# A change to a kernel

A Trainium2 kernel in Tile. Each change is traced through the code before it is run; then its result is given, and at the end why.

## The kernel

This version passes the check below. Parts that the changes do not touch are left out, as marked.

~~~python
from contextlib import ExitStack
import concourse.bass as bass
import concourse.tile as tile
from concourse import mybir
from concourse._compat import with_exitstack
from concourse.masks import make_identity
F32 = mybir.dt.float32
I32 = mybir.dt.int32
BF16 = mybir.dt.bfloat16
F16 = mybir.dt.float16
AF = mybir.ActivationFunctionType
ALU = mybir.AluOpType
AX = mybir.AxisListType
ET = mybir.EngineType
PSUM = bass.MemoryType.PSUM
P = 128
F = 64
T3 = 3 * F
D = 4
G0 = 480
BIG = 4.0e6
J = 8
CH = P * J
W = 128
EPS = 1e-5
MARGIN = 64
# ... lines 27 to 29 left out
IN_RANGE = "a node index, a flag, or the number of windows between two node indices"
def edge_groups(n_edges):
    out, e = [], 0
    while e < n_edges or len(out) % J:
        n = min(2 * P, n_edges - e)
        assert n % 2 == 0
        out += [(e, n // 2), (e + n // 2, n // 2)]
        e += n
    return out
def static_windows(n_nodes, n_edges):
    last = -(-n_nodes // P) * P - 1
    out = []
    for e, n in edge_groups(n_edges):
        lo = e * n_nodes // n_edges - MARGIN
        hi = (e + n) * n_nodes // n_edges + MARGIN
        lo, hi = min(max(lo, 0), last), min(max(hi, 0), last)
        if n < P:
            hi = last
        out.append((lo // P, hi // P - lo // P + 1))
    return out
class Net:
    def __init__(self, tc, aps, n_edges):
        self.tc, self.nc = tc, tc.nc
        self.x, self.src, self.dst, self.att, self.ea, self.wts, self.wbd, self.cols, self.rows, self.wins, self.edst, self.esrc, self.out = aps
        self.E = n_edges
        self.N = self.x.shape[0]
        self.NB = -(-self.N // P)
        self.NP = self.NB * P
        self.NG = self.src.shape[1]
        self.NCH = self.NG // J
        self.full = self.N // P
        self.tail = self.N - self.full * P
    def constants(self, const):
        nc = self.nc
        NG = self.NG
        self.srci = const.tile([P, NG], I32, name="srci")
        nc.sync.dma_start(self.srci, self.src)
        self.wt = const.tile([F, 11, F], F32, name="wt")
        nc.sync.dma_start(self.wt, self.wts)
        self.wb = const.tile([P, P], F32, name="wb")
        nc.scalar.dma_start(self.wb, self.wbd)
        self.col = const.tile([P, 8], F32, name="col")
        nc.sync.dma_start(self.col, self.cols)
        self.row = const.tile([P, 4, F], F32, name="row")
        nc.scalar.dma_start(self.row, self.rows)
        self.ident = const.tile([P, P], F32, name="ident")
        make_identity(nc, self.ident)
        self.i64 = self.ident[0:F, 0:F]
        self.identb = const.tile([P, P], BF16, name="identb")
        nc.vector.tensor_copy(self.identb, self.ident)
        self.bad = const.tile([P, 4], F32, name="bad")
        nc.vector.memset(self.bad, 0.0)
        iota_i = const.tile([P, 4 * P], I32, name="iota_i")
        nc.gpsimd.iota(iota_i, pattern=[[1, 4 * P]], base=0, channel_multiplier=0)
        self.iota = const.tile([P, 3 * P], F32, name="iota")
        nc.vector.tensor_copy(self.iota, iota_i[:, 0 : 3 * P])
        self.ramp = {}
        for n in (2, 3):
            w = -(-n * P // 6) * 2
            ramp = const.tile([P, 3, w + 2], F16, name=f"ramp{n}")
            for r in range(3):
                nc.vector.tensor_copy(ramp[:, r, 0:w], iota_i[:, r * w : (r + 1) * w])
            self.ramp[n] = ramp[:, :, 0:w]
        self.line = const.tile([P, 4 * P], F16, name="line")
        nc.vector.tensor_copy(self.line, iota_i)
        self.drel = const.tile([P, NG], F32, name="drel")
        self.epst = const.tile([P, 1], F32, name="epst")
        nc.vector.memset(self.epst, EPS)
        self.w1 = const.tile([P, F], F32, name="w1")
        self.w2 = const.tile([P, F], F32, name="w2")
# ... lines 100 to 102 left out
        self.wlr2 = const.tile([F, 2 * F], F32, name="wlr2")
        nc.vector.tensor_copy(self.wlr2, self.wt[:, WL2 : WR2 + 1, :].rearrange("p a f -> p (a f)"))
    def check_windows(self, prep):
        nc = self.nc
        NG = self.NG
        dsti = prep.tile([P, NG], I32, name="dsti")
        nc.scalar.dma_start(dsti, self.dst)
        wn = prep.tile([P, 2, NG], F32, name="wn")
        nc.sync.dma_start(wn, self.wins)
        nc.vector.tensor_copy(self.drel, dsti)
        nc.vector.tensor_tensor(self.drel, self.drel, wn[:, 0, :], ALU.subtract)
        over = prep.tile([P, NG], F32, name="over")
        nc.vector.tensor_tensor(over, self.drel, wn[:, 1, :], ALU.is_ge)
        under = prep.tile([P, NG], F32, name="under")
        nc.vector.tensor_single_scalar(under, self.drel, 0.0, ALU.is_lt)
        nc.vector.tensor_tensor(over, over, under, ALU.max)
        nc.vector.tensor_reduce(self.bad[:, 0:1], over, AX.X, ALU.max)
    def verdict(self, pool, psum):
        nc = self.nc
        part = pool.tile([P, 1], F32, name="part")
        nc.vector.tensor_reduce(part, self.bad, AX.X, ALU.max)
        pt = psum.tile([1, P], F32, name="pt")
        nc.tensor.transpose(pt[0:1, :], part, self.ident)
        worst = pool.tile([1, 1], F32, name="worst")
        nc.vector.tensor_reduce(worst, pt[0:1, :], AX.X, ALU.max)
        badi = pool.tile([1, 1], I32, name="badi")
        nc.vector.tensor_single_scalar(badi, worst, 0.0, ALU.is_gt)
        return self.nc.values_load(
            badi[0:1, 0:1], min_val=0, max_val=1, skip_runtime_bounds_check_because=IN_RANGE
        )
    def row_bias(self, r, nb):
        return self.row[:, r, :][:, None, :].to_broadcast([P, nb, F])
    def affine(self, scale, bias, mean, var, gamma, beta):
        nc = self.nc
        nc.scalar.activation(scale, var, AF.Sqrt, bias=self.epst[0 : scale.shape[0], :])
        nc.vector.reciprocal(scale, scale)
        nc.vector.tensor_tensor(scale, scale, gamma, ALU.mult)
        nc.vector.tensor_tensor(bias, mean, scale, ALU.mult)
        nc.vector.tensor_tensor(bias, beta, bias, ALU.subtract)
    def edge_bn(self, pool, stats, n_stats):
        nc = self.nc
        col = self.col
        mv = pool.tile([P, 2], F32, name="mvh")
        nc.vector.bn_aggr(mv, stats[:, 0:n_stats, :].rearrange("p a b -> p (a b)"))
        mo = pool.tile([P, 2], F32, name="mo")
        nc.sync.dma_start(mo[0:F, :], mv[F:P, :])
        nc.scalar.dma_start(mo[F:P, :], mv[0:F, :])
        half = pool.tile([P, 3], F32, name="half")
        nc.vector.tensor_tensor(half[:, 0:2], mv, mo, ALU.add)
        nc.vector.tensor_single_scalar(half[:, 0:2], half[:, 0:2], 0.5, ALU.mult)
        nc.vector.tensor_tensor(half[:, 2:3], mv[:, 0:1], half[:, 0:1], ALU.subtract)
        nc.vector.tensor_tensor(half[:, 2:3], half[:, 2:3], half[:, 2:3], ALU.mult)
        nc.vector.tensor_tensor(half[:, 1:2], half[:, 1:2], half[:, 2:3], ALU.add)
        sb = pool.tile([P, 2], F32, name="sb")
        self.affine(sb[:, 0:1], sb[:, 1:2], half[:, 0:1], half[:, 1:2], col[:, G1 : G1 + 1], col[:, BE1 : BE1 + 1])
        return sb
    def tail_stats(self, stats, n_stats, h):
        for q in range(J // 2):
            n = edge_groups(self.E)[(self.NCH - 1) * J + 2 * q][1]
            if n:
                self.nc.vector.bn_stats(stats[:, n_stats, :], h[:, q * P : q * P + n])
                n_stats += 1
        return n_stats
def together(main, n_main, side, n_side, start=0):
    made = 0
    for i, _ in enumerate(main):
        want = n_side * max(0, i + 1 - start) // max(1, n_main - start)
        while made < want and next(side, None) is None:
            made += 1
    for _ in side:
        pass
@with_exitstack
def fast(ctx: ExitStack, net: Net):
    tc, nc = net.tc, net.nc
    N, NB, NP, NG, NCH, E = net.N, net.NB, net.NP, net.NG, net.NCH, net.E
    wt, col, ident, i64, row = net.wt, net.col, net.ident, net.i64, net.row
    wins = static_windows(N, E)
    bmax = max(b0 + n - 1 for b0, n in wins[:G0])
    dmin = min(b0 for b0, _ in wins[G0:])
    HB = NB // 2
    assert NB % 2 == 0 and G0 % J == 0 and dmin <= bmax + 1
    keep = ctx.enter_context(tc.tile_pool(name="keep", bufs=1))
    psum = ctx.enter_context(tc.tile_pool(name="psum", bufs=1, space=PSUM))
    dram = ctx.enter_context(tc.tile_pool(name="dram", bufs=1, space=bass.MemoryType.DRAM))
    node = ctx.enter_context(tc.tile_pool(name="node", bufs=3))
    X = keep.tile([P, NB, F], F32, name="X")
# ... lines 189 to 193 left out
    rdeg = keep.tile([P, NB], F32, name="rdeg")
    dinv = keep.tile([P, NB], F32, name="dinv")
    dinv2 = keep.tile([P, NB], F32, name="dinv2")
    t_adj = dram.tile([NB - dmin, P, NB * P], BF16, name="t_adj")
    def split(parts, t, rest):
        hi, mid, lo = parts
        nc.scalar.copy(hi, t)
        nc.vector.tensor_tensor(rest, t, hi, ALU.subtract)
        nc.scalar.copy(mid, rest)
        nc.vector.tensor_tensor(lo, rest, mid, ALU.subtract)
    def thirds(t):
        return [t[..., i * F : (i + 1) * F] for i in range(3)]
    def gather_pass(work, n_groups, message, done, m=T3, close=None, closed=()):
        first, last = {}, {}
        for g, (b0, n) in enumerate(wins[:n_groups]):
            for b in range(b0, b0 + n):
                first.setdefault(b, g)
                last[b] = g
        ps = {}
        msg = None
        for g, (b0, n) in enumerate(wins[:n_groups]):
            c, j = divmod(g, J)
            if j == 0:
                msg = message(c)
            oh = work.tile([P, 3 * P + 6], BF16, name="oh", bufs=8)
            ramp = net.ramp[max(n, 2)]
            nc.vector.tensor_scalar(
                oh[:, 0 : 3 * ramp.shape[2]], ramp, net.drel[:, g : g + 1], None, ALU.is_equal
            )
            for b in range(b0, b0 + n):
                if first[b] == g:
                    ps[b] = psum.tile([P, T3 + 1], F32, name="ps", tag="agg", bufs=3)
                nc.tensor.matmul(
                    ps[b][:, 0:m], oh[:, (b - b0) * P : (b - b0 + 1) * P], msg[:, j, 0:m],
                    start=first[b] == g, stop=last[b] == g and b not in closed,
                )
            for b in range(b0, b0 + n):
                if last[b] == g:
                    if b in closed:
                        close(b, ps[b], False)
                    done(b, ps.pop(b))
            if j == J - 1:
                yield
    def hybrid_pass(work, adj, t, xs, done, loops):
        def close(b, ps, start):
            left = (NB if b >= dmin else 0) + (1 if loops else 0)
            for h in range(2 if b >= dmin else 0):
                at = adj.tile([P, HB, P], BF16, name="at")
# ... lines 242 to 244 left out
                for s in range(HB):
                    left -= 1
                    nc.tensor.matmul(ps[:, 0:T3], at[:, s, :], xs[:, h * HB + s, :], start=start, stop=left == 0)
                    start = False
            if loops:
                nc.tensor.matmul(ps[:, 0:T3], net.identb, xs[:, b, :], start=start, stop=True)
        def dense():
            for b in range(bmax + 1, NB):
                ps = psum.tile([P, T3], F32, name="pd", tag="blk", bufs=2)
                close(b, ps, True)
                done(b, ps)
                yield
        closed = range(0 if loops else dmin, NB)
        sums = gather_pass(work, G0, gathered(work, t), done, close=close, closed=closed)
        together(sums, G0 // J, dense(), NB - 1 - bmax)
    def summed(ps):
        r = node.tile([P, F], F32, name="sum3")
        nc.vector.tensor_reduce(r, ps[:, 0:T3].rearrange("p (t f) -> p f t", t=3), AX.X, ALU.add)
        return r
    def rows_of(table, out, g):
        nc.gpsimd.indirect_dma_start(
            out=out,
            out_offset=None,
            in_=table,
            in_offset=bass.IndirectOffsetOnAxis(ap=net.srci[:, g : g + 1], axis=0),
        )
    def gathered(work, table, m=T3, dtype=BF16):
        def message(c):
            msg = work.tile([P, J, m], dtype, name="msg", tag=f"msg{m}", bufs=4)
            for j in range(J):
                rows_of(table, msg[:, j, :], c * J + j)
            return msg
        return message
    def split_messages(work, t):
        msg = work.tile([P, J, T3], BF16, name="parts", bufs=4)
        rest = work.tile([P, J, F], F32, name="rest", bufs=2)
        split(thirds(msg), t, rest)
        return msg
    def table(name, m=T3, dtype=BF16):
        return dram.tile([NP, m], dtype, name=name)
    def to_table(t, xs, b, r):
        rest = node.tile([P, F], F32, name="nrest")
        split(thirds(xs[:, b, :]), r, rest)
        nc.sync.dma_start(t[b * P : (b + 1) * P, :], xs[:, b, :])
    def layernorm(b):
        st = node.tile([P, 6], F32, name="st")
        mv = node.tile([P, 2], F32, name="mv")
        nc.vector.bn_stats(st, X[:, b, :])
        nc.vector.bn_aggr(mv, st)
        sd = node.tile([P, 1], F32, name="sd")
        nc.scalar.activation(sd, mv[:, 1:2], AF.Sqrt, bias=net.epst)
        nc.vector.reciprocal(sd, sd)
        shift = node.tile([P, 1], F32, name="shift")
        nc.vector.scalar_tensor_tensor(shift, mv[:, 0:1], -1.0, sd, ALU.mult, ALU.mult)
        nc.scalar.activation(X[:, b, :], X[:, b, :], AF.Identity, bias=shift, scale=sd)
    def transposed(t):
        m = t.shape[1]
        pt = psum.tile([P, P], F32, name="pxt", tag="a")
        nc.tensor.transpose(pt[0:m, :], t, ident)
        xt = node.tile([P, P], F32, name="xt")
        nc.scalar.copy(xt[0:m, :], pt[0:m, :])
        return xt[0:m, :]
    def times(b, weight):
        xt = transposed(X[:, b, :])
        pr = psum.tile([P, F], F32, name="pr", tag="c", bufs=2)
        nc.tensor.matmul(pr, xt, weight, start=True, stop=True)
        return pr
    def mean_and_own(b, ps):
        cat = node.tile([P, 2 * F], F32, name="cat")
        nc.scalar.activation(cat[:, 0:F], summed(ps), AF.Copy, scale=rdeg[:, b : b + 1])
        nc.scalar.copy(cat[:, F : 2 * F], X[:, b, :])
        return transposed(cat)
    LQ = 125
    LC = E // LQ
    RW = N // LQ // D
    assert LQ * LC == E and LQ * RW * D == N
    KEYS = NB * D
    W0 = dmin * P // D
    n_win = N // D
    def adjacency(kl):
        key = kl.tile([P, n_win], F32, name="key")
        low = kl.tile([P, n_win], F16, name="low")
        t_keys = dram.tile([2 * E + 2 * P], F32, name="t_keys")
        starts = kl.tile([P, RW], I32, name="starts")
        with tc.tile_pool(name="prep", bufs=1) as prep:
            d = prep.tile([LQ, LC + 1], I32, name="d")
            nc.scalar.dma_start(d, bass.AP(tensor=net.edst.tensor, offset=net.edst.offset, ap=[[LC, LQ], [1, LC + 1]]))
            s = prep.tile([LQ, LC], I32, name="s")
            nc.scalar.dma_start(s, net.esrc.rearrange("(q c) -> q c", c=LC))
            df = prep.tile([LQ, LC + 1], F32, name="df")
            nc.vector.tensor_copy(df, d)
            base = prep.tile([LQ, 1], I32, name="base")
            nc.gpsimd.iota(base, pattern=[[0, 1]], base=RW * D, channel_multiplier=-RW * D)
            basef = prep.tile([LQ, 1], F32, name="basef")
            nc.vector.tensor_copy(basef, base)
            rel = prep.tile([LQ, LC], F16, name="rel")
            nc.vector.tensor_scalar(rel, df[:, 0:LC], basef, None, ALU.add)
            yield
            tmp = prep.tile([LQ, LC], I32, name="tmp")
            nc.vector.tensor_tensor(tmp, df[:, 0:LC], df[:, 1 : LC + 1], ALU.is_gt)
            nc.vector.tensor_reduce(net.bad[0:LQ, 1:2], tmp, AX.X, ALU.max)
            yield
            less = prep.tile([LQ, 3 * RW + 1], F32, name="less")
            junk = prep.tile([LQ, LC], F16, name="junk")
            for k in range(3 * RW + 1):
                nc.vector.tensor_scalar(
                    junk, rel, float(D * k), None, ALU.is_lt, ALU.add, accum_out=less[:, k : k + 1]
                )
                if k % 4 == 3:
                    yield
            off = prep.tile([LQ, 1], F32, name="off")
            nc.vector.tensor_scalar(off, less[:, 3 * RW : 3 * RW + 1], float(LC), None, ALU.is_lt)
            nc.vector.tensor_tensor(net.bad[0:LQ, 2:3], less[:, 0:1], off, ALU.max)
            shifts = prep.tile([P, P + 2], F32, name="shifts")
            nc.vector.memset(shifts, 0.0)
            nc.vector.tensor_copy(shifts[:, 1 : P + 1], ident)
            pst = psum.tile([P, RW + 1], F32, name="pst", tag="a")
# ... lines 362 to 366 left out
            before = prep.tile([LQ, 1], I32, name="before")
            nc.gpsimd.iota(before, pattern=[[0, 1]], base=-LC, channel_multiplier=LC)
            beforef = prep.tile([LQ, 1], F32, name="beforef")
            nc.vector.tensor_copy(beforef, before)
            nc.vector.tensor_single_scalar(beforef, beforef, 0.0, ALU.max)
            st = prep.tile([LQ, RW + 1], F32, name="sts")
            nc.vector.tensor_scalar(st, pst[0:LQ, :], beforef, float(E), ALU.add, ALU.min)
            held = prep.tile([LQ, RW], F32, name="held")
            nc.vector.tensor_tensor(held, st[:, 1 : RW + 1], st[:, 0:RW], ALU.subtract)
            nc.vector.tensor_single_scalar(held, held, float(P), ALU.is_gt)
            nc.vector.tensor_reduce(net.bad[0:LQ, 3:4], held, AX.X, ALU.max)
            nc.vector.tensor_single_scalar(starts[0:LQ, :], st[:, 0:RW], 2.0, ALU.mult)
            yield
            kf = prep.tile([LQ, LC], F32, name="kf")
            pairs = prep.tile([LQ, LC, 2], F32, name="pairs")
            nc.vector.tensor_single_scalar(tmp, d[:, 0:LC], D.bit_length() - 1, ALU.arith_shift_right)
            nc.vector.tensor_single_scalar(kf, tmp, float(KEYS), ALU.mult)
            nc.vector.tensor_single_scalar(tmp, d[:, 0:LC], D - 1, ALU.bitwise_and)
            nc.vector.tensor_tensor(kf, kf, tmp, ALU.add)
            yield
            nc.vector.tensor_single_scalar(tmp, s, P.bit_length() - 1, ALU.arith_shift_right)
            nc.vector.scalar_tensor_tensor(kf, tmp, float(D), kf, ALU.mult, ALU.add)
            nc.vector.tensor_single_scalar(tmp, s, P - 1, ALU.bitwise_and)
            nc.vector.tensor_copy(pairs[:, :, 1], tmp)
            yield
            nc.gpsimd.iota(tmp, pattern=[[1, LC]], base=0, channel_multiplier=LC)
            nc.vector.tensor_scalar(df[:, 0:LC], tmp, float(G0 * P), BIG, ALU.is_lt, ALU.mult)
            nc.vector.tensor_tensor(pairs[:, :, 0], kf, df[:, 0:LC], ALU.add)
            nc.scalar.dma_start(t_keys[0 : 2 * E].rearrange("(q c) -> q c", c=2 * LC), pairs.rearrange("q c t -> q (c t)"))
            none = prep.tile([1, 2 * P], F32, name="none")
# ... lines 397 to 400 left out
        with tc.tile_pool(name="rows", bufs=1) as rows:
            first = rows.tile([LQ, RW], I32, name="first")
            nc.gpsimd.iota(first, pattern=[[KEYS, RW]], base=0, channel_multiplier=KEYS * RW)
            firstf = rows.tile([LQ, RW], F32, name="firstf")
            nc.vector.tensor_copy(firstf, first)
            edges = rows.tile([LQ, RW, P, 2], F32, name="edges")
            for r in range(RW):
                nc.gpsimd.indirect_dma_start(
                    out=edges[:, r, :, :].rearrange("q c t -> q (c t)"),
                    out_offset=None,
                    in_=t_keys.rearrange("(a b) -> a b", b=1),
                    in_offset=bass.IndirectOffsetOnAxis(ap=starts[0:LQ, r : r + 1], axis=0),
# ... lines 413 to 415 left out
            for r in range(RW):
                here = edges[:, r, :, 0]
                nc.vector.tensor_scalar(here, here, firstf[:, r : r + 1], None, ALU.subtract)
                pe = psum.tile([P, 2, P], F32, name="ped", tag="a")
                for i in range(2):
# ... lines 421 to 423 left out
                if r % 5 == 4:
                    yield
        yield "ready"
        with tc.tile_pool(name="build", bufs=1) as build:
            for b in range(dmin, NB):
                w0, w1 = b * P // D, min((b + 1) * P // D, n_win)
                a = build.tile([P, NB, P], BF16, name="a", bufs=2)
                if w1 < (b + 1) * P // D:
                    nc.vector.memset(a[:, :, (w1 - w0) * D : P], 0.0)
                for w in range(w0, w1):
                    i = (w - w0) % J
                    if i == 0:
                        n = min(J, w1 - w)
                        lows = build.tile([P, J, P], BF16, name="lows", bufs=3)
                        nc.vector.tensor_tensor(
                            lows[:, 0:n, :],
                            net.line[:, 0:P][:, None, :].to_broadcast([P, n, P]),
                            low[:, w : w + n][:, :, None].to_broadcast([P, n, P]),
                            ALU.is_equal,
                        )
                    keys = build.tile([P, KEYS], BF16, name="keys", bufs=4)
                    nc.vector.tensor_scalar(keys, net.line[:, 0:KEYS], key[:, w : w + 1], None, ALU.is_equal)
                    pb = psum.tile([P, KEYS], F32, name="pb", tag="blk", bufs=2)
                    nc.tensor.matmul(pb, lows[:, i, :], keys, start=True, stop=True)
# ... lines 448 to 454 left out
    def conv1(b, ps):
        nc.vector.tensor_single_scalar(rdeg[:, b : b + 1], ps[:, T3 : T3 + 1], 1.0, ALU.max)
        nc.vector.reciprocal(rdeg[:, b : b + 1], rdeg[:, b : b + 1])
        nc.vector.tensor_single_scalar(dinv2[:, b : b + 1], ps[:, T3 : T3 + 1], 1.0, ALU.add)
        h = mean_and_own(b, ps)
        for weight, bias, func in ((net.w1, BL1, AF.Relu), (wt[:, M1, :], BM1, AF.Relu), (wt[:, M2, :], BM2, AF.Identity)):
            p1 = psum.tile([F, P], F32, name="p1", tag="c", bufs=2)
            nc.tensor.matmul(p1, weight, h, start=True, stop=True)
            h = node.tile([F, P], F32, name="h1")
            nc.scalar.activation(h, p1, func, bias=col[0:F, bias : bias + 1])
        pr = psum.tile([P, 2 * F], F32, name="pr2", tag="c", bufs=2)
        nc.tensor.matmul(pr, h, net.wlr2, start=True, stop=True)
        to_table(t_h, xs, b, pr[:, 0:F])
        nc.vector.tensor_tensor(X[:, b, :], X[:, b, :], pr[:, F : 2 * F], ALU.add)
        nc.vector.tensor_tensor(X[:, b, :], X[:, b, :], row[:, RL2, :], ALU.add)
    t_x = table("t_x", T3 + 2)
    t_h = table("t_h")
    with tc.tile_pool(name="xs0", bufs=1) as xp:
        xs = xp.tile([P, NB, T3], BF16, name="xs")
        with tc.tile_pool(name="work0", bufs=1) as work, tc.tile_pool(name="kl", bufs=1) as kl:
            with tc.tile_pool(name="wins", bufs=1) as prep:
                net.check_windows(prep)
                XC = J
                for b0 in range(0, NB, XC):
                    nb = min(XC, NB - b0)
                    parts = prep.tile([P, XC, T3 + 2], BF16, name="xparts", bufs=2)
                    rest = prep.tile([P, XC, F], F32, name="xrest", bufs=2)
                    split(thirds(parts[:, 0:nb, :]), X[:, b0 : b0 + nb, :], rest[:, 0:nb, :])
                    nc.vector.memset(parts[:, 0:nb, T3 : T3 + 2], 1.0)
                    nc.sync.dma_start(t_x[b0 * P : (b0 + nb) * P, :].rearrange("(b p) f -> p b f", p=P), parts[:, 0:nb, :])
            made = adjacency(kl)
            sums = gather_pass(work, NG, gathered(work, t_x, T3 + 2), conv1, m=T3 + 1)
            ahead = 0
            for step in made:
                if step == "ready":
                    break
                if next(sums, 0) is None:
                    ahead += 1
            together(sums, NCH - ahead, made, n_build)
        nc.scalar.activation(dinv, dinv2, AF.Sqrt)
        nc.vector.reciprocal(dinv, dinv)
        nc.vector.reciprocal(dinv2, dinv2)
        t_y = table("t_y", F, F32)
        def conv2(b, ps):
            nc.vector.scalar_tensor_tensor(X[:, b, :], summed(ps), rdeg[:, b : b + 1], X[:, b, :], ALU.mult, ALU.add)
            layernorm(b)
            pr = times(b, wt[:, W1A, :])
            yr = node.tile([P, F], F32, name="yr")
            nc.vector.tensor_tensor(yr, pr, row[:, R1, :], ALU.add)
            nc.sync.dma_start(t_y[b * P : (b + 1) * P, :], yr)
        with tc.tile_pool(name="work1", bufs=1) as work, tc.tile_pool(name="adj1", bufs=3) as adj:
            hybrid_pass(work, adj, t_h, xs, conv2, False)
    HC = J // 2 * P
    t_e = dram.tile([NCH, P, HC], F32, name="t_e")
    t_a = table("t_a", F, F32)
    with tc.tile_pool(name="keep1", bufs=1) as keep1, tc.tile_pool(name="work2", bufs=2) as work:
        hT = keep1.tile([F, NP], F32, name="hT")
        stats = keep1.tile([P, NCH + J // 2, 6], F32, name="stats")
        n_stats = 0
        message = gathered(work, t_y, F, F32)
        for c in range(NCH):
            ec = work.tile([P, HC], F32, name="ec", bufs=3)
            nc.sync.dma_start(ec, net.ea[c])
            msg = message(c)
            pe = psum.tile([P, HC], F32, name="pe", tag="c", bufs=2)
            for q in range(J // 2):
                at = slice(q * P, (q + 1) * P)
                both = msg[:, 2 * q : 2 * q + 2, :].rearrange("p s f -> p (s f)")
                nc.tensor.matmul(pe[:, at], net.wb, ec[:, at], start=True, stop=False)
                nc.tensor.matmul(pe[:, at], both, ident, start=False, stop=True)
            h = work.tile([P, HC], F32, name="h", bufs=3)
            nc.scalar.copy(h, pe)
            nc.scalar.dma_start(t_e[c], h)
            if c < NCH - 1:
                nc.vector.bn_stats(stats[:, n_stats, :], h)
                n_stats += 1
            else:
                n_stats = net.tail_stats(stats, n_stats, h)
        sb = net.edge_bn(keep1, stats, n_stats)
        def silu_message(c):
            h = work.tile([P, HC], F32, name="h", bufs=3)
            nc.sync.dma_start(h, t_e[c])
            s = work.tile([P, HC], F32, name="s")
            nc.scalar.activation(s, h, AF.Sigmoid, bias=sb[:, 1:2], scale=sb[:, 0:1])
            z = work.tile([P, HC], F32, name="z")
            nc.vector.tensor_scalar(z, h, sb[:, 0:1], sb[:, 1:2], ALU.mult, ALU.add)
            nc.vector.tensor_tensor(z, z, s, ALU.mult)
            pm = psum.tile([P, HC], F32, name="pm", tag="blk", bufs=2)
            for q in range(J // 2):
                nc.tensor.transpose(pm[:, q * P : (q + 1) * P], z[:, q * P : (q + 1) * P], ident)
            return split_messages(work, pm.rearrange("p (j f) -> p j f", j=J))
        nst = keep1.tile([F, NB, 6], F32, name="nst")
        def update(b, ps):
            ct = mean_and_own(b, ps)
            ph = psum.tile([F, P], F32, name="ph", tag="c", bufs=2)
            nc.tensor.matmul(ph, net.w2, ct, start=True, stop=True)
            at = slice(b * P, (b + 1) * P)
            nc.scalar.activation(hT[:, at], ph, AF.Identity, bias=col[0:F, B2 : B2 + 1])
            nc.vector.bn_stats(nst[:, b, :], hT[:, b * P : min(b * P + P, N)])
        for _ in gather_pass(work, NG, silu_message, update):
            pass
        nmv = keep1.tile([F, 2], F32, name="nmv")
        nc.vector.bn_aggr(nmv, nst.rearrange("p a b -> p (a b)"))
        nsb = keep1.tile([F, 2], F32, name="nsb")
        net.affine(nsb[:, 0:1], nsb[:, 1:2], nmv[:, 0:1], nmv[:, 1:2], col[0:F, G2 : G2 + 1], col[0:F, BE2 : BE2 + 1])
        for b0 in range(0, NB, 4):
            nb = min(4, NB - b0)
            n = nb * P
            at = slice(b0 * P, b0 * P + n)
            s = work.tile([F, 4 * P], F32, name="ns", tag="wide", bufs=4)
            nc.scalar.activation(s[:, 0:n], hT[:, at], AF.Sigmoid, bias=nsb[:, 1:2], scale=nsb[:, 0:1])
            z = work.tile([F, 4 * P], F32, name="nz", tag="wide", bufs=4)
            nc.vector.tensor_scalar(z[:, 0:n], hT[:, at], nsb[:, 0:1], nsb[:, 1:2], ALU.mult, ALU.add)
            nc.vector.tensor_tensor(z[:, 0:n], z[:, 0:n], s[:, 0:n], ALU.mult)
            pz = psum.tile([P, 4, F], F32, name="pz", tag="agg", bufs=3)
            for i in range(nb):
# ... lines 571 to 573 left out
            st = node.tile([P, 4, 6], F32, name="st4", bufs=2)
            mv = node.tile([P, 4, 2], F32, name="mv4", bufs=2)
# ... lines 576 to 578 left out
            sd = node.tile([P, 4], F32, name="sd4", bufs=2)
            nc.scalar.activation(sd[:, 0:nb], mv[:, 0:nb, 1], AF.Sqrt, bias=net.epst)
            nc.vector.reciprocal(sd[:, 0:nb], sd[:, 0:nb])
            for i in range(nb):
                nc.vector.tensor_scalar(
                    X[:, b0 + i, :], X[:, b0 + i, :], mv[:, i, 0:1], sd[:, i : i + 1], ALU.subtract, ALU.mult
                )
            pt = psum.tile([F, 4 * P], F32, name="px4", tag="blk", bufs=2)
            for i in range(nb):
                nc.tensor.transpose(pt[:, i * P : (i + 1) * P], X[:, b0 + i, :], ident)
            xt = work.tile([F, 4 * P], F32, name="xt4", tag="wide", bufs=4)
            nc.scalar.copy(xt[:, 0:n], pt[:, 0:n])
            pr = psum.tile([P, 4, F], F32, name="pr4", tag="c", bufs=2)
            for i in range(nb):
                nc.tensor.matmul(pr[:, i, :], xt[:, i * P : (i + 1) * P], wt[:, WG2, :], start=True, stop=True)
            ar = work.tile([P, 4, F], F32, name="ar")
# ... lines 595 to 597 left out
    with tc.tile_pool(name="xs3", bufs=2) as xp:
        xs = xp.tile([P, NB, T3], BF16, name="xs")
        def weighted_sum(b, ps):
            nc.vector.tensor_tensor(X[:, b, :], X[:, b, :], summed(ps), ALU.add)
            layernorm(b)
            pr = times(b, wt[:, WG3, :])
            gr = node.tile([P, F], F32, name="gr")
            nc.vector.tensor_scalar(gr, pr, dinv[:, b : b + 1], None, ALU.mult)
            to_table(t_g, xs, b, gr)
        with tc.tile_pool(name="work3", bufs=1) as work:
            attf = work.tile([P, NG], F32, name="attf")
            nc.scalar.dma_start(attf, net.att)
            a_rows = gathered(work, t_a, F, F32)
            def weighted(c):
                msg = a_rows(c)
                by = attf[:, c * J : (c + 1) * J][:, :, None].to_broadcast([P, J, F])
                nc.vector.tensor_tensor(msg, msg, by, ALU.mult)
                return split_messages(work, msg)
            for _ in gather_pass(work, NG, weighted, weighted_sum):
                pass
        with tc.tile_pool(name="work4", bufs=1) as work, tc.tile_pool(name="adj4", bufs=3) as adj:
            for hop in range(3):
                final = hop == 2
                t_next = None if final else table(f"t_g{hop + 1}")
                xs_next = None if final else xp.tile([P, NB, T3], BF16, name="xs")
                def hopped(b, ps, final=final, t_next=t_next, xs_next=xs_next):
                    total = summed(ps)
                    if not final:
                        gr = node.tile([P, F], F32, name="gr")
                        nc.scalar.activation(gr, total, AF.Copy, scale=dinv2[:, b : b + 1])
                        to_table(t_next, xs_next, b, gr)
                        return
                    xb = X[:, b, :]
                    nc.vector.scalar_tensor_tensor(xb, total, dinv[:, b : b + 1], xb, ALU.mult, ALU.add)
                    nc.vector.tensor_tensor(xb, xb, row[:, RG3, :], ALU.add)
                    layernorm(b)
# ... lines 634 to 638 left out
def general(ctx: ExitStack, net: Net):
    tc, nc = net.tc, net.nc
    N, NB, NP, NG, NCH, E = net.N, net.NB, net.NP, net.NG, net.NCH, net.E
    wt, col, ident, i64, iota = net.wt, net.col, net.ident, net.i64, net.iota
    full, tail = net.full, net.tail
    groups = [(b, min(4, NB - b)) for b in range(0, NB, 4)]
    keep = ctx.enter_context(tc.tile_pool(name="gkeep", bufs=1))
    psum = ctx.enter_context(tc.tile_pool(name="gpsum", bufs=2, space=PSUM))
    dram = ctx.enter_context(tc.tile_pool(name="gdram", bufs=1, space=bass.MemoryType.DRAM))
    attf = keep.tile([P, NG], F32, name="gattf")
    nc.scalar.dma_start(attf, net.att)
    X = keep.tile([P, NB, F], F32, name="gX")
# ... lines 651 to 654 left out
    G = keep.tile([P, NB, F], F32, name="gG")
    aggT = keep.tile([F + 1, NP + W], F32, name="aggT")
    dinv = keep.tile([P, NB], F32, name="gdinv")
    dinv2 = keep.tile([P, NB], F32, name="gdinv2")
    pick = keep.tile([F + 1, F], F32, name="pick")
    nc.vector.memset(pick, 0.0)
    nc.vector.memset(pick[F : F + 1, :], 1.0)
    drel = keep.tile([P, NG], F32, name="gdrel")
    d3 = drel.rearrange("p (c j) -> p c j", j=J)
    lo = keep.tile([P, NCH], F32, name="lo")
    nspan = keep.tile([P, NCH], F32, name="nspan")
    with tc.tile_pool(name="gprep", bufs=1) as prep:
        dsti = prep.tile([P, NG], I32, name="gdsti")
        nc.scalar.dma_start(dsti, net.dst)
        nc.vector.tensor_copy(drel, dsti)
        for op, res in ((ALU.min, lo), (ALU.max, nspan)):
            part = prep.tile([P, NCH], F32, name="gpart", bufs=2)
            nc.vector.tensor_reduce(part, d3, AX.X, op)
            for c0 in range(0, NCH, P):
                n = min(P, NCH - c0)
                pt = psum.tile([P, P], F32, name="gpt", tag="a")
                nc.tensor.transpose(pt[0:n, :], part[:, c0 : c0 + n], ident)
                m1 = prep.tile([P, 1], F32, name="m1", bufs=2)
                nc.vector.tensor_reduce(m1[0:n, :], pt[0:n, :], AX.X, op)
                pb = psum.tile([P, P], F32, name="gpb", tag="b")
                nc.tensor.transpose(pb[:, 0:n], m1[0:n, :].to_broadcast([n, P]), ident[0:n, 0:n])
                nc.vector.tensor_copy(res[:, c0 : c0 + n], pb[:, 0:n])
    nc.vector.tensor_tensor(d3, d3, lo[:, :, None].to_broadcast([P, NCH, J]), ALU.subtract)
    nc.vector.tensor_tensor(nspan, nspan, lo, ALU.subtract)
    win = keep.tile([1, NCH], I32, name="win")
    nc.vector.tensor_copy(win, lo[0:1, :])
    count = keep.tile([1, NCH], I32, name="count")
    nc.vector.tensor_copy(count, nspan[0:1, :])
    nc.vector.tensor_single_scalar(count, count, W.bit_length() - 1, ALU.arith_shift_right)
    nc.vector.tensor_scalar(count, count, 1.0, None, ALU.add)
    work = ctx.enter_context(tc.tile_pool(name="gwork", bufs=1))
    node = ctx.enter_context(tc.tile_pool(name="gnode", bufs=2))
    def segment_sum(message, m=F, weighted=False):
        nc.vector.memset(aggT[0:m, :], 0.0)
        with tc.For_i(0, NCH, 1) as c:
# ... lines 695 to 699 left out
            pos = work.tile([1, 1], I32, name="pos")
            nc.vector.tensor_copy(pos, win[0:1, bass.ds(c, 1)])
            idx = work.tile([P, J], I32, name="idx")
            nc.vector.tensor_copy(idx, net.srci[:, here])
            rel = work.tile([P, J], F32, name="rel")
            nc.vector.tensor_copy(rel, drel[:, here])
            wgt = None
            if weighted:
                wgt = work.tile([P, J], F32, name="wgt")
                nc.vector.tensor_copy(wgt, attf[:, here])
            msg = work.tile([P, J, m], F32, name="gmsg", tag="gmsg")
            message(c, idx, msg)
            with tc.For_i(0, n_win, 1):
                oh = work.tile([P, J, W], F32, name="goh")
                for j in range(J):
                    if weighted:
                        nc.vector.tensor_scalar(
                            oh[:, j, :], iota[:, 0:W], rel[:, j : j + 1], wgt[:, j : j + 1], ALU.is_equal, ALU.mult
                        )
                    else:
                        nc.vector.tensor_scalar(oh[:, j, :], iota[:, 0:W], rel[:, j : j + 1], None, ALU.is_equal)
                pa = psum.tile([F + 1, W], F32, name="pa", tag="agg")
                for j in range(J):
                    nc.tensor.matmul(pa[0:m, :], msg[:, j, 0:m], oh[:, j, :], start=j == 0, stop=j == J - 1)
                at = nc.values_load(
                    pos, [ET.DVE], min_val=0, max_val=N, skip_runtime_bounds_check_because=IN_RANGE
                )
                acc = aggT[0:m, bass.ds(at, W)]
                nc.vector.tensor_tensor(acc, acc, pa[0:m, :], ALU.add)
                nc.vector.tensor_scalar(rel, rel, float(-W), None, ALU.add)
                nc.vector.tensor_scalar(pos, pos, float(W), None, ALU.add)
    def gathered(table, m=F):
        def message(c, idx, msg):
            if m > F:
                nc.vector.memset(msg[:, :, F:m], 1.0)
            for j in range(J):
                nc.gpsimd.indirect_dma_start(
                    out=msg[:, j, 0:F],
                    out_offset=None,
                    in_=table,
                    in_offset=bass.IndirectOffsetOnAxis(ap=idx[:, j : j + 1], axis=0),
                )
        return message
    def table(name):
        return dram.tile([NP, F], F32, name=name)
    def to_table(t, b0, nb, r):
        nc.sync.dma_start(t[b0 * P : (b0 + nb) * P, :].rearrange("(b p) f -> p b f", p=P), r)
    def x_transposed(b0, nb):
        pt = psum.tile([F, 4 * P], F32, name="gpxt", tag="a")
        for i in range(nb):
            nc.tensor.transpose(pt[:, i * P : (i + 1) * P], X[:, b0 + i, :], ident)
        xt = node.tile([F, 4 * P], F32, name="gxt")
        nc.scalar.copy(xt[:, 0 : nb * P], pt[:, 0 : nb * P])
        return xt
    def mean_transposed(b0, nb):
        n = nb * P
        at = slice(b0 * P, b0 * P + n)
        pd = psum.tile([F, 4 * P], F32, name="pd", tag="a")
        nc.tensor.matmul(pd[:, 0:n], pick, aggT[:, at], start=True, stop=True)
        rd = node.tile([F, 4 * P], F32, name="rd")
        nc.vector.tensor_single_scalar(rd[:, 0:n], pd[:, 0:n], 1.0, ALU.max)
        nc.vector.reciprocal(rd[:, 0:n], rd[:, 0:n])
        nc.vector.tensor_tensor(rd[:, 0:n], rd[:, 0:n], aggT[0:F, at], ALU.mult)
        return rd
    def to_rows(t, nb, weight):
        pr = psum.tile([P, 4, F], F32, name="gpr", tag="b")
        for i in range(nb):
            nc.tensor.matmul(pr[:, i, :], t[:, i * P : (i + 1) * P], weight, start=True, stop=True)
        return pr[:, 0:nb, :]
    def layernorm(b0, nb):
        st = node.tile([P, 4, 6], F32, name="gst")
        mv = node.tile([P, 4, 2], F32, name="gmv")
# ... lines 772 to 774 left out
        sd = node.tile([P, 4], F32, name="gsd")
        nc.scalar.activation(sd[:, 0:nb], mv[:, 0:nb, 1], AF.Sqrt, bias=net.epst)
        nc.vector.reciprocal(sd[:, 0:nb], sd[:, 0:nb])
        for i in range(nb):
# ... lines 779 to 782 left out
    pdeg = psum.tile([P, NB], F32, name="pdeg", tag="b")
# ... lines 784 to 790 left out
    for b0, nb in groups:
# ... lines 792 to 794 left out
        p1 = psum.tile([F, 4 * P], F32, name="gp1", tag="c")
        nc.tensor.matmul(p1[:, 0:n], wt[:, WR1, :], xt[:, 0:n], start=True, stop=False)
        nc.tensor.matmul(p1[:, 0:n], wt[:, WL1, :], mean[:, 0:n], start=False, stop=True)
        h = node.tile([F, 4 * P], F32, name="gh1", tag="t", bufs=3)
        nc.scalar.activation(h[:, 0:n], p1[:, 0:n], AF.Relu, bias=col[0:F, BL1 : BL1 + 1])
        for weight, bias, func in ((M1, BM1, AF.Relu), (M2, BM2, AF.Identity)):
            p2 = psum.tile([F, 4 * P], F32, name="gp2", tag="c")
            nc.tensor.matmul(p2[:, 0:n], wt[:, weight, :], h[:, 0:n], start=True, stop=True)
            h = node.tile([F, 4 * P], F32, name="gh2", tag="t", bufs=3)
            nc.scalar.activation(h[:, 0:n], p2[:, 0:n], func, bias=col[0:F, bias : bias + 1])
        hr = node.tile([P, 4, F], F32, name="ghr", tag="r")
# ... lines 806 to 812 left out
    for b0, nb in groups:
# ... lines 814 to 818 left out
        yr = node.tile([P, 4, F], F32, name="gyr", tag="r")
        nc.vector.tensor_tensor(yr[:, 0:nb, :], to_rows(xt, nb, wt[:, W1A, :]), net.row_bias(R1, nb), ALU.add)
        to_table(t_y, b0, nb, yr[:, 0:nb, :])
    HC = J // 2 * P
    t_e = dram.tile([NCH, P, HC], F32, name="gt_e")
    stats = keep.tile([P, NCH + J // 2, 6], F32, name="gstats")
    message = gathered(t_y)
    def edges(c):
        ec = work.tile([P, HC], F32, name="gec")
        h = work.tile([P, HC], F32, name="gh")
        idx = work.tile([P, J], I32, name="gidx")
        msg = work.tile([P, J, F], F32, name="gmsg2", tag="gmsg")
# ... lines 831 to 835 left out
        pe = psum.tile([P, HC], F32, name="gpe", tag="c")
# ... lines 837 to 848 left out
    sb = net.edge_bn(keep, stats, n_stats)
    def silu_message(c, idx, msg):
        h = work.tile([P, HC], F32, name="gh")
        nc.sync.dma_start(h, t_e[bass.ds(c, 1)].rearrange("a p n -> (a p) n"))
        s = work.tile([P, HC], F32, name="gs")
        nc.scalar.activation(s, h, AF.Sigmoid, bias=sb[:, 1:2], scale=sb[:, 0:1])
        z = work.tile([P, HC], F32, name="gz")
        nc.vector.tensor_scalar(z, h, sb[:, 0:1], sb[:, 1:2], ALU.mult, ALU.add)
        nc.vector.tensor_tensor(z, z, s, ALU.mult)
        pm = psum.tile([P, HC], F32, name="gpm", tag="c")
        for q in range(J // 2):
            nc.tensor.transpose(pm[:, q * P : (q + 1) * P], z[:, q * P : (q + 1) * P], ident)
        nc.scalar.copy(msg.rearrange("p j f -> p (j f)"), pm)
    segment_sum(silu_message)
    nst = keep.tile([F, len(groups), 6], F32, name="gnst")
    for g, (b0, nb) in enumerate(groups):
# ... lines 865 to 867 left out
        ph = psum.tile([F, 4 * P], F32, name="gph", tag="c")
# ... lines 869 to 873 left out
    nmv = keep.tile([F, 2], F32, name="gnmv")
    nc.vector.bn_aggr(nmv, nst.rearrange("p a b -> p (a b)"))
    nsb = keep.tile([F, 2], F32, name="gnsb")
    net.affine(nsb[:, 0:1], nsb[:, 1:2], nmv[:, 0:1], nmv[:, 1:2], col[0:F, G2 : G2 + 1], col[0:F, BE2 : BE2 + 1])
    t_a = table("gt_a")
    for b0, nb in groups:
        n = nb * P
        at = slice(b0 * P, b0 * P + n)
        s = node.tile([F, 4 * P], F32, name="gns", tag="t", bufs=3)
        nc.scalar.activation(s[:, 0:n], aggT[0:F, at], AF.Sigmoid, bias=nsb[:, 1:2], scale=nsb[:, 0:1])
        z = node.tile([F, 4 * P], F32, name="gnz", tag="t", bufs=3)
# ... lines 885 to 890 left out
        ar = node.tile([P, 4, F], F32, name="gar", tag="r")
# ... lines 892 to 894 left out
    def scaled(r, b0, nb, by):
        gb = G[:, b0 : b0 + nb, :]
        nc.vector.tensor_tensor(gb, r, by[:, b0 : b0 + nb][:, :, None].to_broadcast([P, nb, F]), ALU.mult)
        return gb
# ... lines 899 to 928 left out
def kernel_body(ctx: ExitStack, tc: tile.TileContext, aps, n_edges: int):
    nc = tc.nc
    net = Net(tc, aps, n_edges)
    const = ctx.enter_context(tc.tile_pool(name="const", bufs=1))
    net.constants(const)
    fast(net)
    with tc.tile_pool(name="check", bufs=1) as pool, tc.tile_pool(name="cpsum", bufs=1, space=PSUM) as psum:
        bad = net.verdict(pool, psum)
    with tc.If(bad > 0):
        general(net)
def kernel(**inputs):
# ... lines 940 to 943 left out
    N = a["x"].shape[0]
    E = a["src"].shape[0]
    NG = len(edge_groups(E))
    NCH = NG // J
    slot = np.concatenate([g * P + np.arange(n) for g, (_, n) in enumerate(edge_groups(E))])
    def by_group(v, fill):
        padded = np.full(NG * P, fill, v.dtype)
        padded[slot] = v.reshape(-1)
        return np.ascontiguousarray(padded.reshape(NG, P).T)
# ... lines 953 to 972 left out
    wins = np.array(static_windows(N, E), np.float32).T * P
# ... lines 974 to 989 left out
    args = [
        nc.dram_tensor(k, v.shape, mybir.dt.from_np(v.dtype), kind="ExternalInput").ap()
        for k, v in arrays.items()
    ]
    out = nc.dram_tensor("out_0", (N, F), F32, kind="ExternalOutput").ap()
# ... lines 995 to 999 left out
~~~

## The check

Each version is built for the chip and then run in the instruction-level simulator with its race detector on. The run must end, and the outputs must be finite and agree with the reference within bounds. A version can fail by a data race, a semaphore race, a deadlock, NaN or inf, wrong values, a read of memory that it has not written, or a refusal by the build. The simulator fills memory that was never written with NaN and refuses most reads of bytes that still belong to an earlier tile. Tile gives a tile its slot at its first write; tiles of one tag take their slots in the order in which the code first writes them, while other ready work may be reordered; a deadlock over slots is found when the kernel is built.

## Change 1, to the kernel above

~~~diff
--- before.py
+++ after.py
@@ -203,7 +203,15 @@
         nc.vector.tensor_tensor(lo, rest, mid, ALU.subtract)
     def thirds(t):
         return [t[..., i * F : (i + 1) * F] for i in range(3)]
-    def gather_pass(work, n_groups, message, done, m=T3, close=None, closed=()):
+    OW = 3 * P + 6
+    def ramp_of(*groups):
+        return net.ramp[max(2, *(wins[g][1] for g in groups))]
+    def one_hot(oh, g, ramp):
+        nc.vector.tensor_scalar(oh[:, 0 : 3 * ramp.shape[2]], ramp, net.drel[:, g : g + 1], None, ALU.is_equal)
+    def chunk_ramp(c):
+        ramp = ramp_of(*range(c * J, (c + 1) * J))
+        return ramp, 3 * ramp.shape[2]
+    def gather_pass(work, n_groups, message, done, m=T3, close=None, closed=(), ready=None):
         first, last = {}, {}
         for g, (b0, n) in enumerate(wins[:n_groups]):
             for b in range(b0, b0 + n):
@@ -215,11 +223,13 @@
             c, j = divmod(g, J)
             if j == 0:
                 msg = message(c)
-            oh = work.tile([P, 3 * P + 6], BF16, name="oh", bufs=8)
-            ramp = net.ramp[max(n, 2)]
-            nc.vector.tensor_scalar(
-                oh[:, 0 : 3 * ramp.shape[2]], ramp, net.drel[:, g : g + 1], None, ALU.is_equal
-            )
+            if ready is None:
+                oh = work.tile([P, OW], BF16, name="oh", bufs=8)
+                one_hot(oh, g, ramp_of(g))
+            else:
+                if j == 0:
+                    ohs = ready(c)
+                oh = ohs[:, j, :]
             for b in range(b0, b0 + n):
                 if first[b] == g:
                     ps[b] = psum.tile([P, T3 + 1], F32, name="ps", tag="agg", bufs=3)
@@ -512,7 +522,13 @@
         stats = keep1.tile([P, NCH + J // 2, 6], F32, name="stats")
         n_stats = 0
         message = gathered(work, t_y, F, F32)
+        t_oh = dram.tile([NCH, P, J * OW], BF16, name="t_oh")
         for c in range(NCH):
+            ramp, width = chunk_ramp(c)
+            ohs = work.tile([P, J * OW], BF16, name="ohs", bufs=3)
+            for j in range(J):
+                one_hot(ohs[:, j * width : (j + 1) * width], c * J + j, ramp)
+            nc.scalar.dma_start(t_oh[c, :, 0 : J * width], ohs[:, 0 : J * width])
             ec = work.tile([P, HC], F32, name="ec", bufs=3)
             nc.sync.dma_start(ec, net.ea[c])
             msg = message(c)
@@ -534,11 +550,8 @@
         def silu_message(c):
             h = work.tile([P, HC], F32, name="h", bufs=3)
             nc.sync.dma_start(h, t_e[c])
-            s = work.tile([P, HC], F32, name="s")
-            nc.scalar.activation(s, h, AF.Sigmoid, bias=sb[:, 1:2], scale=sb[:, 0:1])
             z = work.tile([P, HC], F32, name="z")
-            nc.vector.tensor_scalar(z, h, sb[:, 0:1], sb[:, 1:2], ALU.mult, ALU.add)
-            nc.vector.tensor_tensor(z, z, s, ALU.mult)
+            nc.scalar.activation(z, h, AF.Silu, bias=sb[:, 1:2], scale=sb[:, 0:1])
             pm = psum.tile([P, HC], F32, name="pm", tag="blk", bufs=2)
             for q in range(J // 2):
                 nc.tensor.transpose(pm[:, q * P : (q + 1) * P], z[:, q * P : (q + 1) * P], ident)
@@ -551,7 +564,12 @@
             at = slice(b * P, (b + 1) * P)
             nc.scalar.activation(hT[:, at], ph, AF.Identity, bias=col[0:F, B2 : B2 + 1])
             nc.vector.bn_stats(nst[:, b, :], hT[:, b * P : min(b * P + P, N)])
-        for _ in gather_pass(work, NG, silu_message, update):
+        def one_hots(c):
+            _, width = chunk_ramp(c)
+            ohs = work.tile([P, J * OW], BF16, name="ohs", bufs=3)
+            nc.scalar.dma_start(ohs[:, 0 : J * width], t_oh[c, :, 0 : J * width])
+            return ohs[:, 0 : J * width].rearrange("p (j w) -> p j w", j=J)
+        for _ in gather_pass(work, NG, silu_message, update, ready=one_hots):
             pass
         nmv = keep1.tile([F, 2], F32, name="nmv")
         nc.vector.bn_aggr(nmv, nst.rearrange("p a b -> p (a b)"))
~~~

### Trace

1. The diff, hunk by hunk.
- `OW`, `ramp_of`, `one_hot`, `chunk_ramp`: helpers over `wins`, `net.ramp` and `net.drel`. `gather_pass` gains `ready=None`.
- `gather_pass` body: without `ready`, the old `oh` tile (tag `oh`, 8 slots). With it, `ohs = ready(c)` once per chunk and `oh = ohs[:, j, :]`.
- Edge loop: new DRAM tile `t_oh` [NCH, P, J*OW] BF16. Tag `ohs` in work2, 3 slots, eight vector writes, one store from the scalar queue.
- `silu_message`: tile `s`, its sigmoid and two vector instructions go; one `AF.Silu` writes `z`.
- `one_hots(c)`: loads `ohs` from `t_oh`; it is passed as `ready` to the third gather only.

2. Are the widths right? In `constants`, `w = -(-n * P // 6) * 2`. For n=2, 256/6 rounds up to 43, so w=86 and 3w=258. For n=3, 384/6=64, so w=128 and 3w=384. `net.ramp[n]` is `ramp[:, :, 0:w]`, so `ramp.shape[2]` is 86 or 128. `OW` = 390, so J*OW = 3120 columns; J*width is 2064 or 3072. Both fit.

3. Can `ramp_of` ask for a missing key? The keys are 2 and 3. The old code indexed `net.ramp[max(n, 2)]` for every group in passes over all NG groups, and the conv1 pass still does so through `ramp_of(g)`. A chunk's maximum is one of those same values, raised to 2. `chunk_ramp(NCH-1)` covers groups up to NCH*J-1 = NG-1, since `edge_groups` pads to a multiple of J and `wins` has one entry per group. No key or index is outside.

4. Does a wider ramp alter the result? Take a chunk with seven groups of n=2 and one of n=3. All eight use the n=3 ramp: column v holds v, for v from 0 to 383. A group with n=2 has matmuls reading columns 0:128 and 128:256 only. Each column v is 1 where `drel` equals v, the same as under the 258-wide ramp, whose first 256 columns also hold v. Ones and zeros are exact in BF16, and F16 holds integers to 383 exactly. Closed by `oh[:, (b - b0) * P : (b - b0 + 1) * P]`.

5. Where do the bytes lie? Writer, j=0: columns 0:width. j=4 with width 258: 1032:1290. j=7: 1806:2064. Each passes through `oh[:, 0 : 3 * ramp.shape[2]]`, which is exactly the slice. Reader: `ohs[:, 0 : J * width].rearrange("p (j w) -> p j w", j=J)` gives [P, 8, width], and j=7 starts at 1806. The width comes from the same `chunk_ramp(c)`. Start bytes j*516 or j*768 are multiples of 2 and of 4. Input [P,3,86] against output [P,258] is element for element, 258 on both sides, from an unchanged instruction form.

6. Is an unwritten byte read? The store covers columns 0:J*width of both SBUF tile and `t_oh[c]`; the load has the same bounds. Columns beyond are never read. A matmul stops at n*P ≤ width. `net.drel` is filled in `check_windows` before the first gather and no printed line writes it later, so the edge loop reads the same values that the third gather used to read.

7. Is the DRAM round trip ordered? The Trainium skill says that DMAs on the same queue are not ordered, and a dependent one must wait for the first's completion semaphore. Both accesses are to a tile from the `dram` pool, in the traced program; the framework records the read after write and emits that wait. Each c has its own first-dimension slice, so neighbouring chunks share no bytes. No manual address escapes the tracking here: `t_oh[c, :, 0 : J * width]` is a plain slice.

8. Slots of `ohs`. First loop: c=0,1,2 take three slots; c=3 needs the store of c=0 done. That store waits for nothing later. Final store releases before the second phase reuses the slot. Second phase: order is `message(c)`, then `ready(c)`, then matmuls of the chunk. The load for c=3 waits for chunk 0's matmuls. Those need the `parts` copies of chunk 0 on ScalarE. Could the c=3 load sit ahead of these copies on ScalarE's stream and block them? The slot is assigned only after chunk 0's readers have been scheduled, hence after their producers. No cycle. Only one chunk's `ohs` is live by code order, below three.

9. Is the generator's lifetime a problem? `ohs` in `gather_pass` is set at j=0 of every chunk and held to j=7, as `msg` is. A window open across chunks keeps `ps[b]`, not `oh`. `work` inside `one_hots` is work2 when the gather is consumed, because the `for _ in gather_pass(...)` runs inside that `with`. The hybrid passes and the other full gathers leave `ready` None and get the old instructions.

10. PSUM. Tags are `agg` 3, `blk` 2, `c` 2, `a` 1: eight banks, unchanged. The accumulation flags per block are unchanged. The new ScalarE instruction reads and writes SBUF, so no new bank meeting arises.

11. SBUF. `ohs` is 3120*2 = 6240 bytes, three slots 18720. Removed from work2: `oh` 780 bytes times 8 = 6240, and `s` 2048 times 2 = 4096. Growth is about 8.2 KiB. N is not printed, but `KEYS` = NB*4 indexes `net.line`, 512 wide, so NB ≤ 128. At that bound `X` is 32 KiB and `hT` 64 KiB; the listed work2 tags (`ec`, `h`, `msg64`, `parts`, `rest`, `z`, `wide`, `ar`, `ohs`) come to roughly 70 KiB. The constants are near 15 KiB plus 8 bytes per group. That is below about 208 KiB. The earlier `xs` pool is closed by then. No refusal for space follows.

12. `AF.Silu`. The operands are legal: SBUF fp32 in and out, bias and scale [P,1] fp32. ScalarE computes func(scale*in+bias), so z = x'·sigmoid(x') with x' = scale*h+bias, equal to the removed three instructions. The Trainium skill lists Silu among the functions; it gives no ulp budget for it. `z` is written whole before the transposes. The removed `s` has no other reader; the later `s` is its own tile tagged `wide`. Whether the simulator models Silu closely is not visible; the retained Sigmoid at the node stage neither helps nor hurts.

13. Neighbours on the engines. In the edge loop, vector one-hots feed only the store; `bn_stats` is independent. A store from the scalar queue waits for all eight vector writes through tracked dependencies. DMA shape: 128 partitions, one contiguous run each, far below the descriptor limit.

14. Weighing. No fault was followed to a failure. The riskiest new access is the load of `t_oh[c]`, closed by the identical slice and width from `chunk_ramp(c)` in a tracked DRAM tile. What remains is Silu's support and accuracy, and the size of the `t_oh` DRAM tile (about 0.8 MB per chunk). The forecast is a pass.

Verdict before the run: it passes the check (chance of passing: 77 in 100).

### Result

The version passed the check. It also gave the right result on a Trainium2 chip.

## Why change 1 passed

A near version read memory that it had not written, or went out of bounds:

~~~text
RuntimeError: Attempt to read data for sbuf tensor ohs_41125 (id: 6638) accessed memory that's potentially conflicting with
  - at_40888 (line 250, id: 6616)
  - ohs_40975 (line 527, id: 6626)
~~~

From that version to this one:

~~~diff
--- before.py
+++ after.py
@@ -209,6 +209,7 @@
     def one_hot(oh, g, ramp):
         nc.vector.tensor_scalar(oh[:, 0 : 3 * ramp.shape[2]], ramp, net.drel[:, g : g + 1], None, ALU.is_equal)
-    def chunk_width(c):
-        return 3 * ramp_of(*range(c * J, (c + 1) * J)).shape[2]
+    def chunk_ramp(c):
+        ramp = ramp_of(*range(c * J, (c + 1) * J))
+        return ramp, 3 * ramp.shape[2]
     def gather_pass(work, n_groups, message, done, m=T3, close=None, closed=(), ready=None):
         first, last = {}, {}
@@ -524,8 +525,8 @@
         t_oh = dram.tile([NCH, P, J * OW], BF16, name="t_oh")
         for c in range(NCH):
-            width = chunk_width(c)
+            ramp, width = chunk_ramp(c)
             ohs = work.tile([P, J * OW], BF16, name="ohs", bufs=3)
             for j in range(J):
-                one_hot(ohs[:, j * width : (j + 1) * width], c * J + j, net.ramp[2 if width < OW else 3])
+                one_hot(ohs[:, j * width : (j + 1) * width], c * J + j, ramp)
             nc.scalar.dma_start(t_oh[c, :, 0 : J * width], ohs[:, 0 : J * width])
             ec = work.tile([P, HC], F32, name="ec", bufs=3)
@@ -565,5 +566,5 @@
             nc.vector.bn_stats(nst[:, b, :], hT[:, b * P : min(b * P + P, N)])
         def one_hots(c):
-            width = chunk_width(c)
+            _, width = chunk_ramp(c)
             ohs = work.tile([P, J * OW], BF16, name="ohs", bufs=3)
             nc.scalar.dma_start(ohs[:, 0 : J * width], t_oh[c, :, 0 : J * width])
~~~

The likeliest break is a chunk whose widest window count is 3. Its `width` is 3*128 = 384, so each group's slice of `ohs` must be filled over 384 columns. Now `ramp, width = chunk_ramp(c)` returns both from one object, and `one_hot` writes `3 * ramp.shape[2]` columns, exactly `width`. The store and the load use the same `J * width`, so every byte they read has been written.

The near version chose the ramp with `net.ramp[2 if width < OW else 3]`. `OW` is 3*128 + 6 = 390, while `width` is only 258 or 384. Both are below 390, so ramp 2 was always taken. In a wide chunk each group wrote 258 of its 384 columns and left 126 unwritten, 1008 per chunk. The likely reader is the store `nc.scalar.dma_start(t_oh[c, :, 0 : J * width], ...)`: the message says that a read of `ohs_41125` met bytes still held by `at_40888` and `ohs_40975`, earlier owners of that memory. It does not name the reading instruction.

The deciding facts, the widths against 390, come from the code. The refusal of such bytes is the checker's stated rule. By the code, stale columns 258:384 would also reach the third-block matmul of a group with three blocks; the near version on a chip is not run.

The trace in hindsight. Step 5 decided it: each write is "exactly the slice", with `width` and ramp from one `chunk_ramp(c)`; step 6 carried that to the store and load. Step 2's widths, 258 and 384 against 390, recount correctly. Step 11 is false in "The constants are near 15 KiB": the printed constant tiles, without `srci` and `drel`, add to 12112 bytes, 11.8 KiB, with some lines left out. Its growth is about right: 18720 - 6240 - 4096 = 8384 bytes, counted from tile sizes before padding. The successful build settles its space verdict. Step 14 named the `t_oh[c]` load as riskiest; the near fault lay in the fill before the store. Step 12's doubt about Silu is settled by both passes, within the check's bounds.

To carry over. When one-hots of mixed widths are packed into one tile and moved by a single DMA, check for every possible width that the source chosen for the fill writes exactly the packed stride, and evaluate any threshold that picks the source with real numbers, padding constants included.
